# A change to a kernel

A Trainium2 kernel in raw Bass. Each change is traced through the code before it is run; then its result is given, and at the end why.

## The inputs

From the reference program:

~~~python
kernel_name = 'mk_vit_tower_postln_d1_tok_img768_r4_76e0e3'
~~~

The reference program's inputs, by name, type and shape:

~~~text
x: float32 [64, 3, 112, 112]
L0_tok_W: float32 [192, 768]
L0_attn_w_attn: float32 [192, 576]
L0_attn_b_attn: float32 [576]
L0_attn_w_proj: float32 [192, 192]
L0_attn_b_proj: float32 [192]
L0_attn_rel_emb: float32 [511, 16]
L0_ffn_Wg: float32 [8, 192]
L0_ffn_bg: float32 [8]
L0_ffn_Wqkv: float32 [576, 192]
L0_ffn_bqkv: float32 [576]
L0_ffn_Wproj: float32 [192, 192]
L0_ffn_bproj: float32 [192]
L0_ffn_A: float32 [8, 16, 192]
L0_ffn_ba: float32 [8, 16]
L0_ffn_Bm: float32 [8, 576, 16]
L0_ffn_bb: float32 [8, 576]
~~~

## The kernel

This version passes the check below. Parts that the changes do not touch are left out, as marked.

~~~python
from contextlib import ExitStack
import concourse.bass as bass
from concourse import mybir
F32 = mybir.dt.float32
BF16 = mybir.dt.bfloat16
U32 = mybir.dt.uint32
ALU = mybir.AluOpType
ACT = mybir.ActivationFunctionType
AX = mybir.AxisListType
S = 49
T = 2 * S
TILES = 32
TOK = TILES * T
NB = 128
BLOCKS = (TOK + NB - 1) // NB
E = 192
C = 96
H = 12
KX = 6
NE = 8
R = 16
ER = NE * R
PB = 64
# ... lines 24 to 30 stand in the diff
OS = 3
VR = 6
VB = 4
SCALE = 0.25
# ... lines 35 to 41 stand in the diff
def tokens(b):
    return min(NB, TOK - NB * b)
def last_tile(b):
    return (NB * b + tokens(b) - 1) // T
def first_use(b):
    return max(0, -(-(NB * b - T + 1) // T))
def block_of(t):
    return (T * t + T - 1) // NB
CHAINS = [(1, t) for t in range(LEAD)]
# ... lines 51 to 53 left out
SLOT1 = [CHAINS.index((1, t)) for t in range(TILES)]
SLOT2 = [CHAINS.index((2, t)) for t in range(TILES)]
def by_slot(slots):
    return lambda n: [b for b in range(BLOCKS) if slots[b] == n]
START = [SLOT1[first_use(b)] for b in range(BLOCKS)]
DONE1 = [SLOT1[last_tile(b)] + (b == BLOCKS - 1) for b in range(BLOCKS)]
DONE2 = [SLOT2[last_tile(b)] + (b == BLOCKS - 1) for b in range(BLOCKS)]
FIRST = -3
SLOTS = max(DONE2) + 3
WORK = {n: 0.0 for n in range(-9, SLOTS)}
# ... lines 64 to 69 left out
EMBED = [max(FIRST, n - 3) for n in START]
QKV1 = [max(FIRST + 1, n - 2) for n in START]
QKV2 = [max(DONE1[b] + 5, SLOT2[first_use(b)] - 2) for b in range(BLOCKS)]
# ... lines 73 to 76 left out
def window(slots, b):
    if slots is EMBED:
        first, last = max(FIRST, START[b] - 8, QKV1[b] - 4), max(FIRST, QKV1[b] - 1)
    elif slots is QKV1:
        first, last = max(FIRST + 1, START[b] - 5, EMBED[b] + 1), max(FIRST + 1, START[b] - 2)
    else:
        first, last = DONE1[b] + 5, max(DONE1[b] + 5, SLOT2[first_use(b)] - 2)
    first, last = max([first] + slots[b - 1:b]), min([last] + slots[b + 1:b + 2])
    apart = [n for n in range(first, last + 1) if n not in slots[:b] + slots[b + 1:]]
    return apart or range(first, last + 1)
for _ in range(40):
# ... lines 88 to 94 left out
turns = by_slot(QKV1)
out1 = by_slot([n + 2 for n in DONE1])
turns1 = by_slot([n + 3 for n in DONE1])
# ... lines 98 to 100 left out
def moves(t):
    found = []
    for s in range(2):
        at = 0
        while at < S:
            b, row = divmod(T * t + S * s + at, NB)
            k = min(NB - row, S - at)
            found.append((b, row, s, at, k))
            at += k
    return found
def moved(t):
    return 32 * sum(len(moves(u)) for u in range(t % VB, t + 1, VB))
def tiles_from(n, slots):
    return [t for t in range(TILES) if slots[block_of(t)] == n]
def attention(n):
    return CHAINS[n] if 0 <= n < len(CHAINS) else (0, 0)
def pieces(b):
# ... lines 118 to 124 stand in the diff
        def sem(name):
            return ctx.enter_context(nc.semaphore(name))
        ps = ctx.enter_context(nc.psum_tensor("ps", [128, 8, 512], F32))
# ... lines 128 to 134 stand in the diff
        eps_col = sb("eps_col", [128, 1])
# ... lines 136 to 157 stand in the diff
                self.res = [sb(f"res{n}_{u}", [128, E]) for u in range(2)]
                self.st = sb(f"st{n}", [128, 6])
                self.pad = sb(f"pad{n}", [1, 1])
                self.mv = sb(f"mv{n}", [128, BLOCKS, 2])
                self.lnv = sb(f"lnv{n}", [128, BLOCKS])
                self.rstd = sb(f"rstd{n}", [128, BLOCKS])
                self.shift = sb(f"shift{n}", [128, BLOCKS])
                self.qk_done = sem(f"qk_done{n}")
                self.qk_ready = sem(f"qk_ready{n}")
                self.kbd_ready = sem(f"kbd_ready{n}")
                self.v_done = sem(f"v_done{n}")
                self.v_rows = sem(f"v_rows{n}")
                self.v_ready = [sem(f"v_ready{n}_{u}") for u in range(VB)]
# ... lines 171 to 177 left out
                self.ln_ready = sem(f"ln_ready{n}")
        L1 = Layer(1)
        L2 = Layer(2)
# ... lines 181 to 185 left out
        o_sb = [sb(f"o{u}", [128, E]) for u in range(OS)]
        nmax = sb("nmax", [128, BLOCKS])
        ex = sb("ex", [128, NE])
# ... lines 189 to 192 left out
        en = sb("en", [128, NE])
        pick0 = sb("pick0", [128, NE])
        pick1 = sb("pick1", [128, NE])
        comb = sb("comb", [128, 1 + NE])
        hw = sb("hw", [128, ER])
        scores_done = sem("scores_done")
# ... lines 199 to 209 left out
        h_ready = sem("h_ready")
        htr_done = sem("htr_done")
        ht_ready = sem("ht_ready")
# ... lines 213 to 217 left out
        router_step = sem("router_step")
        hw_ready = sem("hw_ready")
        hwtr_done = sem("hwtr_done")
        hwt_ready = sem("hwt_ready")
        x0_loaded = [sem(f"x0_loaded{u}") for u in range(3)]
        tokw_loaded = [sem(f"tokw_loaded{u}") for u in range(3)]
        x_loaded = [sem(f"x_loaded{u}") for u in range(XS)]
# ... lines 225 to 231 stand in the diff
        b2_loaded = sem("b2_loaded")
        p2_loaded = sem("p2_loaded")
        out_stored = [sem(f"out_stored{u}") for u in range(OS)]
        pool_step = sem("pool_step")
        masks_ready = sem("masks_ready")
        ones_ready = sem("ones_ready")
        zeros_ready = sem("zeros_ready")
        block = ctx.enter_context(nc.Block())
        @block.sync
        def _(sp):
            def load_x(b):
                sp.dma_start(xs[:, b % XS], x[b]).then_inc(x_loaded[b % XS], 16)
            for u in range(3):
                sp.dma_start(xs[:, 0, 2 * u:2 * u + 2], x[0, :, 2 * u:2 * u + 2]).then_inc(x0_loaded[u], 16)
# ... lines 246 to 263 stand in the diff
                    for e in range(2):
                        sp.dma_start(L.vbd[t % VB][e * PB + at:e * PB + at + k, s].rearrange("p (u e c) -> p u e c", u=3, e=2)[:, :, e],
                                     L.vrow[b % VR][row:row + k, e * C:(e + 1) * C].rearrange("p (u c) -> p u c", u=3)).then_inc(L.v_ready[t % VB], 16)
            sp.wait_ge(zeros_ready, 2)
            for n in range(FIRST, SLOTS):
                for b in embeds(n):
                    if b + XS < BLOCKS:
                        sp.wait_ge(emb_done, b + 1)
                        load_x(b + XS)
                for t in tiles_from(n - 1, QKV1):
                    place_values(L1, t, SLOT1)
                for t in tiles_from(n - 1, QKV2):
                    place_values(L2, t, SLOT2)
                for b in out2(n):
                    k = tokens(b)
                    sp.wait_ge(L2.ln_ready, b + 1)
                    sp.dma_start(out[first_token(b):first_token(b) + k], o_sb[b % OS][0:k]
                                 ).then_inc(out_stored[b % OS], 16)
            for u in range(OS):
                sp.wait_ge(out_stored[u], 16 * len(range(u, BLOCKS, OS)))
        @block.gpsimd
        def _(pool):
            nc.gpsimd.memset(causal[:], 0.0).then_inc(pool_step, 1)
            pool.wait_ge(pool_step, 1)
            cz = causal[:].rearrange("p (h j) -> p h j", h=6)
            for p0 in (0, PB):
                nc.gpsimd.affine_select(out=cz[p0:p0 + 64], in_=cz[p0:p0 + 64], compare_op=ALU.is_ge, fill=NEG,
                                        base=0, pattern=[[0, 6], [-1, S]], channel_multiplier=1
                                        ).then_inc(pool_step, 1)
            pool.wait_ge(pool_step, 3)
# ... lines 294 to 300 stand in the diff
                L, slot_of = (L1, SLOT1) if layer == 1 else (L2, SLOT2)
# ... lines 302 to 322 stand in the diff
                for b in out2(n):
                    if b >= OS:
# ... lines 325 to 330 stand in the diff
                k = tokens(b)
                if free:
                    pe.wait_ge(*free)
                if b > 0:
                    pe.wait_ge(x_loaded[b % XS], 16 * ((b - 1) // XS + 1 if b % XS == 0 else b // XS + 1))
                for m in range(KX):
# ... lines 337 to 343 stand in the diff
            def transpose_h(b, free):
                k = tokens(b)
                if free:
                    pe.wait_ge(*free)
# ... lines 348 to 367 stand in the diff
                if free:
                    pe.wait_ge(*free)
                for m in range(3):
                    cols = slice(m * 128, (m + 1) * 128)
                    nc.tensor.matmul(ps[:, 4, m * NB:m * NB + k], w2[0:C, 1, cols], h1t[0:C, 1, b % HB2, 0:k],
                                     start=True, stop=False)
                    nc.tensor.matmul(ps[:, 4, m * NB:m * NB + k], w2[:, 0, cols], h1t[:, 0, b % HB2, 0:k],
                                     start=False, stop=False)
                    last = nc.tensor.matmul(ps[:, 4, m * NB:m * NB + k], b2[:, cols], hwt[:, b % HB2, 0:k],
                                            start=False, stop=True)
                last.then_inc(L2.qk_done, 1)
                return L2.qk_ready, b + 1
            def scores(L, t, n):
                if n > 0:
                    pe.wait_ge(sub_ready, n)
                else:
                    pe.wait_ge(masks_ready, 1)
                if L is L1:
                    for half in range(2):
                        rows = slice(64 * half, 64 * half + 64)
                        nc.tensor.matmul(ps[:, half, 0:6 * S], ident2_bf[rows], causal[rows], start=True, stop=False)
                pe.wait_ge(L.kbd_ready, t + 1)
                at = T * t % RING
                for m in range(3):
                    for half in range(2):
                        for s in range(2):
                            last = nc.tensor.matmul(
                                ps[s * PB:s * PB + S, half, m * T:(m + 1) * T],
                                L.q[32 * half:32 * half + 32, m, at + s * S:at + (s + 1) * S],
                                L.kbd[t % 2][32 * half:32 * half + 32, :, m, s * S:(s + 1) * S],
                                start=(L is L2), stop=(L is L2 or m == 2))
                last.then_inc(scores_done, 1)
            def project_v(L, b, parts, free):
                k = tokens(b)
# ... lines 402 to 408 stand in the diff
            def transpose_probs(n):
                pf = probs[n % 2][:].rearrange("p h j -> p (h j)")
                if n > 0:
                    pe.wait_ge(yt_ready, n)
                pe.wait_ge(p_ready, n + 1)
                for half in range(2):
                    for g in range(3):
                        k = (3 * half + g) * 128
                        last = nc.tensor.transpose(ps[0:PP, 2 + half, g * PP:(g + 1) * PP], pf[:, k:k + PP],
                                                   ident[0:PP, 0:PP])
                    last.then_inc(ptr_done[half], 1)
            def weigh_values(L, t, n):
                pe.wait_ge(L.v_ready[t % VB], moved(t))
                values = L.vbd[t % VB][:].rearrange("p s (u c g) -> p s u c g", u=3, g=2)
                for half in range(2):
                    pe.wait_ge(pt_ready[half], n + 1)
                    for s in range(2):
                        for g in range(3):
                            last = nc.tensor.matmul(
                                ps[32 * g:32 * g + 32, 2, half * T + s * S:half * T + (s + 1) * S],
                                values[:, s, (3 * half + g) // 2, :, (3 * half + g) % 2],
                                pt[n % 2][:, 3 * half + g, s * PB:s * PB + S], start=True, stop=True)
                last.then_inc(pv_done, 1)
            def out_project(L, w, b, slot_of, free):
                k, lo = tokens(b), first_token(b)
# ... lines 434 to 441 stand in the diff
                k = tokens(b)
                if free:
# ... lines 444 to 476 stand in the diff
                if layer == 1:
                    scores(L1, t, n)
                if layer == 2:
                    scores(L2, t, n)
                for b in out1(n):
# ... lines 482 to 529 stand in the diff
            for u in range(3):
                act.dma_start(tokw[:, 2 * u:2 * u + 2], tok_w[:, 2 * u:2 * u + 2]).then_inc(tokw_loaded[u], 16)
            act.dma_start(const[:], const_in).then_inc(const_loaded, 16)
# ... lines 533 to 551 stand in the diff
                for slot, at, k in pieces(b):
                    last = nc.scalar.activation(L.q[:, :, slot:slot + k], src[0:64, :, at:at + k], ACT.Copy,
                                                scale=SCALE)
                last.then_inc(L.qk_ready, 1)
            def exponent(n):
# ... lines 557 to 568 stand in the diff
                for half in range(2):
                    act.wait_ge(ptr_done[half], n + 1)
                    nc.scalar.copy(pt[n % 2][:, 3 * half:3 * half + 3, :].rearrange("p g i -> p (g i)"),
                                   ps[0:PP, 2 + half, 0:3 * PP]).then_inc(pt_ready[half], 1)
            def take_y(n, t):
                act.wait_ge(pv_done, n + 1)
                nc.scalar.copy(yt[0:C, :, T * t:T * t + T],
                               ps[0:C, 2, 0:2 * T].rearrange("p (c t) -> p c t", c=2)).then_inc(yt_ready, 1)
            def take_h1(b):
                k, lo = tokens(b), first_token(b)
                act.wait_ge(h1tr_done, b + 1)
# ... lines 580 to 586 stand in the diff
                act.wait_ge(nmax_ready, b + 1)
                nc.scalar.activation(ex[0:k], ps[0:k, 7, ER:ER + NE], ACT.Exp, bias=nmax[0:k, b:b + 1],
                                     accum_out=esum[0:k, 0:1]).then_inc(ex_ready, 1)
# ... lines 590 to 597 stand in the diff
                nc.scalar.activation(L.lnv[0:k, b:b + 1], L.mv[0:k, b, 1:2], ACT.Ln, bias=eps_col[0:k, 0:1]
                                     ).then_inc(L.lnv_ready, 1)
                act.wait_ge(L.lnv_ready, b + 1)
                nc.scalar.activation(L.rstd[0:k, b:b + 1], L.lnv[0:k, b:b + 1], ACT.Exp, scale=-0.5
                                     ).then_inc(L.rstd_ready, 1)
            for n in range(FIRST, SLOTS):
                layer, t = attention(n)
                before, u = attention(n - 1)
                for b in routers(n):
                    router_exp(b)
                for b in turns(n):
# ... lines 609 to 630 stand in the diff
                    take_y(n - 1, u)
                for b in routers(n):
                    take_hw(b)
        @block.vector
        def _(dve):
            nc.vector.memset(probs[0][:], 0.0)
            for u in range(VB):
                last = nc.vector.memset(L1.vbd[u][:], 0.0)
            last.then_inc(zeros_ready, 1)
            nc.vector.memset(probs[1][:], 0.0)
            nc.vector.memset(comb[:], 1.0)
            for u in range(VB):
                last = nc.vector.memset(L2.vbd[u][:], 0.0)
            last.then_inc(zeros_ready, 1)
            nc.vector.memset(yt[C:C + 1, 0, :], 1.0)
# ... lines 646 to 651 stand in the diff
            def spread(a):
                return a[:].rearrange("p (b h) -> p b h", b=2)[:, :, :, None].to_broadcast([PP, 2, 6, S])
            def largest(n):
                dve.wait_ge(scores_done, n + 1)
                nc.vector.tensor_reduce(mx[:].rearrange("p (b h) -> p b h", b=2), score_view, AX.X, ALU.max
                                        ).then_inc(mx_ready, 1)
            def subtract(n):
                dve.wait_ge(mx_ready, n + 1)
                if n >= 2:
# ... lines 661 to 666 stand in the diff
                                        ).then_inc(sum_ready, 1)
            def invert_sums(n):
                dve.wait_ge(sum_ready, n + 1)
                nc.vector.reciprocal(rsum[:], psum[:]).then_inc(rsum_ready, 1)
            def scale_probs(n):
                dve.wait_ge(rsum_ready, n + 1)
                nc.vector.tensor_tensor(probs_view(n), probs_view(n), spread(rsum), ALU.mult).then_inc(p_ready, 1)
            def add_residual(L, b):
                k = tokens(b)
# ... lines 676 to 682 stand in the diff
                dve.wait_ge(L.res_ready, b + 1)
                nc.vector.bn_stats(L.st[0:k], L.res[b % 2][0:k]).then_inc(L.st_ready, 1)
            def ln_aggregate(L, b):
                k = tokens(b)
                dve.wait_ge(L.st_ready, b + 1)
                nc.vector.memset(L.pad[:], 0.0)
                nc.vector.bn_aggr(L.mv[0:k, b, :], L.st[0:k]).then_inc(L.mv_ready, 1)
            def router_max(b):
                k = tokens(b)
                dve.wait_ge(route_done, b + 1)
                nc.vector.tensor_reduce(nmax[0:k, b:b + 1], ps[0:k, 7, ER:ER + NE], AX.X, ALU.max,
                                        negate=True).then_inc(nmax_ready, 1)
            def combine(b):
                k = tokens(b)
                if b > 0:
                    dve.wait_ge(hwtr_done, b)
# ... lines 699 to 707 left out
                nc.vector.scalar_tensor_tensor(out=pick1[0:k], in0=iota8[0:k], scalar=idx8[0:k, 1:2], in1=en[0:k],
                                               op0=ALU.is_equal, op1=ALU.mult).then_inc(router_step, 1)
                dve.wait_ge(router_step, 4 * b + 3)
                nc.vector.tensor_tensor(comb[0:k, 1:1 + NE], pick0[0:k], pick1[0:k], ALU.add).then_inc(router_step, 1)
                dve.wait_ge(router_step, 4 * b + 4)
                nc.vector.tensor_tensor(
# ... lines 714 to 720 stand in the diff
                if layer:
                    largest(n)
                    subtract(n)
                for b in out1(n):
                    add_residual(L1, b)
                for b in out2(n):
                    add_residual(L2, b)
                for b in out1(n):
                    ln_stats(L1, b)
                for b in out2(n):
                    ln_stats(L2, b)
                for b in routers(n):
                    combine(b)
                for b in out1(n):
                    ln_aggregate(L1, b)
                for b in out2(n):
                    ln_aggregate(L2, b)
                if layer:
# ... lines 739 to 744 stand in the diff
_OUT = ((64, 49, 192), 'float32')
def kernel(**inputs):
    import numpy as _np
    import concourse.bacc as _bacc
    from concourse import mybir as _mybir
    from concourse.bass_utils import run_bass_kernel_spmd as _run
    a = {name: _np.asarray(inputs[name]) for name in _INS}
    def zeros(*shape):
        return _np.zeros(shape, _np.float32)
    x = a['x'].reshape(64, 3, 7, 16, 7, 16).transpose(1, 3, 5, 0, 2, 4).reshape(KX, 128, TOK)
    px = zeros(KX, 128, BLOCKS * NB)
    px[:, :, :TOK] = x
    px = px.reshape(KX, 128, BLOCKS, NB).transpose(2, 1, 0, 3)
    tokw = a['L0_tok_W'].T.reshape(KX, 128, E).transpose(1, 0, 2)
# ... lines 759 to 780 stand in the diff
    p1[0:C] = a['L0_attn_w_proj'].reshape(2, C, E).transpose(1, 0, 2)
    p1[C, 0] = a['L0_attn_b_proj']
    p2 = zeros(C + 1, 2, E)
    p2[0:C] = a['L0_ffn_Wproj'].T.reshape(2, C, E).transpose(1, 0, 2)
    p2[C, 0] = a['L0_ffn_bproj']
    lora = zeros(C + 1, 2, ER + NE)
    lora[0:C, :, 0:ER] = a['L0_ffn_A'].reshape(ER, E).T.reshape(2, C, ER).transpose(1, 0, 2)
    lora[0:C, :, ER:] = a['L0_ffn_Wg'].T.reshape(2, C, NE).transpose(1, 0, 2)
    lora[C, 0, 0:ER] = a['L0_ffn_ba'].reshape(ER)
    lora[C, 0, ER:] = a['L0_ffn_bg']
    w2 = zeros(C + 1 + NE, 2, 3 * E)
    w2[0:C] = a['L0_ffn_Wqkv'].T[:, order].reshape(2, C, 3 * E).transpose(1, 0, 2)
    w2[C, 0] = a['L0_ffn_bqkv'][order]
    w2[C + 1:, 0] = a['L0_ffn_bb'][:, order]
# ... lines 795 to 801 stand in the diff
        args.append(nc.dram_tensor(f"in_{name}", laid.shape, _mybir.dt.from_np(laid.dtype),
                                   kind="ExternalInput").ap())
    args.append(nc.dram_tensor("out_0", (TOK, E), _mybir.dt.from_np(_np.dtype(_OUT[1])), kind="ExternalOutput").ap())
    build(nc, *args)
    r = _run(nc, [arrays], core_ids=[0])
    return r.results[0]["out_0"].reshape(_OUT[0])
~~~

## The check

Each version is built for the chip and then run in the instruction-level simulator with its race detector on. The run must end, and the outputs must be finite and agree with the reference within bounds. A version can fail by a data race, a semaphore race, a deadlock, NaN or inf, wrong values, a read of memory that it has not written, or a refusal by the build. The simulator fills memory that was never written with NaN and refuses most reads of bytes that still belong to an earlier tile.

## Change 1, to the kernel above

~~~diff
--- before.py
+++ after.py
@@ -24,7 +24,7 @@
 PP = PB + S
 HB = 3
 HB2 = 8
-TAIL = 64 + S + 1
+AW = NB + S - 1
 RING = 6 * T
 LEAD = 8
 XS = 5
@@ -35,7 +35,6 @@
 LORA_SCALE = 2.0
 EPS = 1e-5
 NEG = -1e30
-POS = 4 * NB
 V0 = 384
 def first_token(b):
     return NB * b
@@ -118,7 +117,7 @@
     slot, n = first_token(b) % RING, tokens(b)
     head = min(n, RING - slot)
     return [(slot, 0, head)] + ([(0, head, n - head)] if n > head else [])
-def build(nc, x, tok_w, w1a_in, w1b_in, pos_in, const_in, p1_in, lora_in, w2_in, b2_in, p2_in, out):
+def build(nc, x, tok_w, w1a_in, w1b_in, add1_in, const_in, p1_in, lora_in, w2_in, b2_in, p2_in, out):
     with ExitStack() as ctx:
         def sb(name, shape, dt=F32):
             return ctx.enter_context(nc.sbuf_tensor(name, shape, dt))
@@ -128,7 +127,7 @@
         const = sb("const", [128, 266])
         ident = const[:, 0:128]
         ident2 = const[:, 128:256]
-        kmask = const[0:64, 256:258]
+        kmask = const[:, 256:258]
         iota8 = const[:, 258:266]
         ident2_bf = sb("ident2_bf", [128, 128], BF16)
         causal = sb("causal", [128, 6 * S], BF16)
@@ -136,22 +135,30 @@
         xs = sb("xs", [128, XS, KX, NB])
         tokw = sb("tokw", [128, KX, E])
         w1a = sb("w1a", [128, 3 * E])
-        w1b = sb("w1b", [128, 3 * E])
+        w1b = sb("w1b", [128, V0 - 256 + E])
+        add1 = sb("add1", [128, 3 * AW + 3 + E])
+        qk_add = add1[:, 0:3 * AW].rearrange("p (m n) -> p m n", m=3)
+        qk_bias = add1[:, 3 * AW:3 * AW + 3]
+        v_add = add1[:, 3 * AW + 3:3 * AW + 3 + E]
         p1 = sb("p1", [C + 1, 2, E])
         lora = sb("lora", [C + 1, 2, ER + NE])
         w2 = sb("w2", [C + 1 + NE, 2, 3 * E])
         b2 = sb("b2", [ER, 3 * E])
         p2 = sb("p2", [C + 1, 2, E])
         h = sb("h", [128, BLOCKS, E])
-        ht0 = sb("ht0", [128, HB, NB])
-        tail = sb("tail", [128, TOK])
+        ht0 = sb("ht0", [128, HB, 2, NB])
         yt = sb("yt", [C + 1, 2, TOK])
         h1t = sb("h1t", [C + 1 + NE, 2, HB2, NB])
         hwt = sb("hwt", [ER, HB2, NB])
+        qk1 = sb("qk1", [128, 3, RING])
         class Layer:
             def __init__(self, n):
-                self.q = sb(f"q{n}", [64, 3, RING])
-                self.k = sb(f"k{n}", [64, 3, RING])
+                if n == 1:
+                    self.q, self.k, self.mask, self.scale = qk1[0:64], qk1[64:128], kmask[64:128], SCALE
+                else:
+                    self.q = sb(f"q{n}", [64, 3, RING])
+                    self.k = sb(f"k{n}", [64, 3, RING])
+                    self.mask, self.scale = kmask[0:64], 1.0
                 self.kbd = [sb(f"kbd{n}_{u}", [64, 2, 3, T]) for u in range(2)]
                 self.vrow = [sb(f"vrow{n}_{u}", [128, E]) for u in range(VR)]
                 self.vbd = [sb(f"vbd{n}_{u}", [PP, 2, E]) for u in range(VB)]
@@ -225,7 +232,9 @@
         const_loaded = sem("const_loaded")
         w1a_loaded = sem("w1a_loaded")
         w1b_loaded = sem("w1b_loaded")
-        pos_loaded = [sem(f"pos_loaded{u}") for u in range(2)]
+        add1_loaded = sem("add1_loaded")
+        add1_ready = sem("add1_ready")
+        v1_ready = sem("v1_ready")
         p1_loaded = sem("p1_loaded")
         lora_loaded = sem("lora_loaded")
         w2_loaded = sem("w2_loaded")
@@ -246,18 +255,17 @@
             load_x(1)
             sp.dma_start(w1a[:], w1a_in).then_inc(w1a_loaded, 16)
             sp.dma_start(w1b[:], w1b_in).then_inc(w1b_loaded, 16)
-            sp.dma_start(tail[64:128, 0:POS], pos_in[:, 0:POS]).then_inc(pos_loaded[0], 16)
+            sp.dma_start(add1[:], add1_in).then_inc(add1_loaded, 16)
             load_x(2)
             load_x(3)
             sp.dma_start(p1[:], p1_in).then_inc(p1_loaded, 16)
-            sp.dma_start(tail[64:128, POS:TOK], pos_in[:, POS:TOK]).then_inc(pos_loaded[1], 16)
             sp.dma_start(lora[:], lora_in).then_inc(lora_loaded, 16)
             load_x(4)
             sp.dma_start(w2[:], w2_in).then_inc(w2_loaded, 16)
             sp.dma_start(b2[:], b2_in).then_inc(b2_loaded, 16)
             sp.dma_start(p2[:], p2_in).then_inc(p2_loaded, 16)
             def place_values(L, t, slot_of):
-                sp.wait_ge(L.v_rows, block_of(t) + 1)
+                sp.wait_ge(v1_ready if L is L1 else L.v_rows, block_of(t) + 1)
                 if t >= VB:
                     sp.wait_ge(pv_done, slot_of[t - VB] + 1)
                 for b, row, s, at, k in moves(t):
@@ -294,7 +302,10 @@
             nc.gpsimd.memset(eps_col[:], EPS)
             pool.wait_ge(const_loaded, 16)
             nc.gpsimd.tensor_copy(ident2_bf[:], ident2).then_inc(masks_ready, 1)
+            upper = masks_ready, 1
+            moved_k = masks_ready, 1
             def block_diagonal(n):
+                nonlocal moved_k
                 layer, t = attention(n)
                 if not layer:
                     return
@@ -302,21 +313,40 @@
                 pool.wait_ge(L.qk_ready, block_of(t) + 1)
                 if t >= 2:
                     pool.wait_ge(scores_done, slot_of[t - 2] + 1)
+                if L is L1:
+                    pool.wait_ge(*upper)
                 at = T * t % RING
                 for e in range(2):
-                    last = nc.gpsimd.tensor_scalar(L.kbd[t % 2][:, e], L.k[:, :, at:at + T], kmask[:, e:e + 1], 1.0,
+                    last = nc.gpsimd.tensor_scalar(L.kbd[t % 2][:, e], L.k[:, :, at:at + T], L.mask[:, e:e + 1], L.scale,
                                                    ALU.mult, ALU.mult)
                 last.then_inc(L.kbd_ready, 1)
+                if L is L1:
+                    moved_k = L1.kbd_ready, t + 1
             def normalise(L, b, to):
-                k = tokens(b)
+                nonlocal upper
+                k = tokens(b)
+                pool.wait_ge(*moved_k)
                 pool.wait_ge(L.rstd_ready, b + 1)
                 nc.gpsimd.tensor_scalar(L.shift[0:k, b:b + 1], L.mv[0:k, b, 0:1], L.rstd[0:k, b:b + 1], -1.0,
                                         ALU.mult, ALU.mult).then_inc(L.shift_ready, 1)
                 pool.wait_ge(L.shift_ready, b + 1)
                 nc.gpsimd.tensor_scalar(to, L.res[b % 2][0:k], L.rstd[0:k, b:b + 1], L.shift[0:k, b:b + 1],
                                         ALU.mult, ALU.add).then_inc(L.ln_ready, 1)
-            block_diagonal(0)
-            block_diagonal(1)
+                upper = L.ln_ready, b + 1
+            def bias_values(b):
+                nonlocal upper
+                k = tokens(b)
+                if b == 0:
+                    pool.wait_ge(add1_loaded, 16)
+                pool.wait_ge(*moved_k)
+                pool.wait_ge(L1.v_rows, b + 1)
+                nc.gpsimd.tensor_tensor(L1.vrow[b % VR][0:k], L1.vrow[b % VR][0:k], v_add[0:k], ALU.add
+                                        ).then_inc(v1_ready, 1)
+                upper = v1_ready, b + 1
+            for n in (-2, -1):
+                block_diagonal(n + 2)
+                for b in turns(n):
+                    bias_values(b)
             for n in range(SLOTS):
                 for b in out1(n):
                     normalise(L1, b, h[0:tokens(b), b, :])
@@ -325,6 +355,8 @@
                         pool.wait_ge(out_stored[b % OS], 16 * (b // OS))
                     normalise(L2, b, o_sb[b % OS][0:tokens(b)])
                 block_diagonal(n + 2)
+                for b in turns(n):
+                    bias_values(b)
         @block.tensor
         def _(pe):
             def embed(b, free):
@@ -337,7 +369,7 @@
                     if b == 0 and m % 2 == 0:
                         pe.wait_ge(x0_loaded[m // 2], 16)
                         pe.wait_ge(tokw_loaded[m // 2], 16)
-                    last = nc.tensor.matmul(ps[0:k, 5, 0:E], xs[:, b % XS, m, 0:k], tokw[:, m, :],
+                    last = nc.tensor.matmul(ps[0:k, 7, 0:E], xs[:, b % XS, m, 0:k], tokw[:, m, :],
                                             start=(m == 0), stop=(m == KX - 1))
                 last.then_inc(emb_done, 1)
                 return h_ready, b + 1
@@ -348,20 +380,27 @@
                 pe.wait_ge(h_ready, b + 1)
                 if b == 0:
                     pe.wait_ge(const_loaded, 16)
-                nc.tensor.transpose(ps[:, 6, 0:k], h[0:k, b, 0:128], ident[0:k, 0:k])
-                nc.tensor.transpose(ps[0:64, 6, 128:128 + k], h[0:k, b, 128:E], ident[0:k, 0:k]
-                                    ).then_inc(htr_done, 1)
+                nc.tensor.transpose(ps[:, 5, 0:k], h[0:k, b, 0:128], ident[0:k, 0:k])
+                nc.tensor.transpose(ps[0:64, 5, NB:NB + k], h[0:k, b, 128:E], ident[0:k, 0:k]).then_inc(htr_done, 1)
                 return ht_ready, b + 1
-            def project_qk1(b, free):
-                k, lo = tokens(b), first_token(b)
-                if free:
-                    pe.wait_ge(*free)
+            def project_qkv1(b, *free):
+                k = tokens(b)
+                for emptied in free:
+                    if emptied:
+                        pe.wait_ge(*emptied)
+                features, rest = ht0[:, b % HB, 0, :], ht0[:, b % HB, 1, :]
+                def chunk(m):
+                    return ps[:, 4:6, :].rearrange("p b n -> p (b n)")[:, 256 + m * NB:256 + m * NB + k]
+                values = ps[:, 5, NB:NB + E]
                 for m in range(3):
-                    nc.tensor.matmul(ps[:, 4, m * NB:m * NB + k], w1a[:, m * 128:(m + 1) * 128],
-                                     ht0[:, b % HB, 0:k], start=True, stop=False)
-                    last = nc.tensor.matmul(ps[:, 4, m * NB:m * NB + k], w1b[0:TAIL, m * 128:(m + 1) * 128],
-                                            tail[0:TAIL, lo:lo + k], start=False, stop=True)
-                last.then_inc(L1.qk_done, 1)
+                    nc.tensor.matmul(chunk(m), w1a[:, m * NB:(m + 1) * NB], features[:, 0:k], start=(m != 1), stop=False)
+                nc.tensor.matmul(values, features, w1a[:, V0:V0 + E], start=False, stop=False)
+                nc.tensor.matmul(chunk(0), w1b[0:64, 0:NB], rest[0:64][:, 0:k], start=False, stop=False)
+                nc.tensor.matmul(chunk(2), w1b[64:128, 0:NB], rest[64:128][:, 0:k], start=False, stop=False)
+                nc.tensor.matmul(chunk(1), w1b[0:64, NB:2 * NB], rest[0:64][:, 0:k], start=False, stop=True
+                                 ).then_inc(L1.qk_done, 1)
+                nc.tensor.matmul(values, rest[64:128], w1b[64:128, NB:NB + E], start=False, stop=True
+                                 ).then_inc(L1.v_done, 1)
                 return L1.qk_ready, b + 1
             def project_qk2(b, free):
                 k, lo = tokens(b), first_token(b)
@@ -402,7 +441,7 @@
                 if free:
                     pe.wait_ge(*free)
                 for m, (src, w) in enumerate(parts):
-                    last = nc.tensor.matmul(ps[0:k, 6, 0:E], src[:, 0:k], w[:, V0:V0 + E],
+                    last = nc.tensor.matmul(ps[0:k, 5, 0:E], src[:, 0:k], w[:, V0:V0 + E],
                                             start=(m == 0), stop=(m == len(parts) - 1))
                 last.then_inc(L.v_done, 1)
                 return L.v_rows, b + 1
@@ -434,8 +473,8 @@
                 if free:
                     pe.wait_ge(*free)
                 pe.wait_ge(yt_ready, slot_of[last_tile(b)] + 1)
-                nc.tensor.matmul(ps[0:k, 5, 0:E], yt[0:C, 1, lo:lo + k], w[0:C, 1, :], start=True, stop=False)
-                nc.tensor.matmul(ps[0:k, 5, 0:E], yt[:, 0, lo:lo + k], w[:, 0, :], start=False, stop=True
+                nc.tensor.matmul(ps[0:k, 6, 0:E], yt[0:C, 1, lo:lo + k], w[0:C, 1, :], start=True, stop=False)
+                nc.tensor.matmul(ps[0:k, 6, 0:E], yt[:, 0, lo:lo + k], w[:, 0, :], start=False, stop=True
                                  ).then_inc(L.proj_done, 1)
                 return L.res_ready, b + 1
             def transpose_h1(b, free):
@@ -444,33 +483,32 @@
                     pe.wait_ge(*free)
                 pe.wait_ge(L1.ln_ready, b + 1)
                 for c in range(2):
-                    last = nc.tensor.transpose(ps[0:C, 4, c * NB:c * NB + k], h[0:k, b, c * C:(c + 1) * C],
+                    last = nc.tensor.transpose(ps[0:C, 6, c * NB:c * NB + k], h[0:k, b, c * C:(c + 1) * C],
                                                ident[0:k, 0:k])
                 last.then_inc(h1tr_done, 1)
                 return h1t_ready, b + 1
-            def route(b):
+            def route(b, free):
                 k, lo = tokens(b), first_token(b)
-                if b > 0:
-                    pe.wait_ge(hwt_ready, b)
+                if free:
+                    pe.wait_ge(*free)
                 pe.wait_ge(h1t_ready, b + 1)
                 nc.tensor.matmul(ps[0:k, 7, 0:ER + NE], h1t[0:C, 1, b % HB2, 0:k], lora[0:C, 1, :],
                                  start=True, stop=False)
                 nc.tensor.matmul(ps[0:k, 7, 0:ER + NE], h1t[0:C + 1, 0, b % HB2, 0:k], lora[:, 0, :],
                                  start=False, stop=True).then_inc(route_done, 1)
-            def transpose_hw(b):
-                k = tokens(b)
+                return hw_ready, b + 1
+            def transpose_hw(b, free):
+                k = tokens(b)
+                if free:
+                    pe.wait_ge(*free)
                 pe.wait_ge(hw_ready, b + 1)
-                nc.tensor.transpose(ps[0:1 + NE, 7, 128:128 + k], comb[0:k], ident[0:k, 0:k])
-                nc.tensor.transpose(ps[0:ER, 7, 0:k], hw[0:k], ident[0:k, 0:k]).then_inc(hwtr_done, 1)
-            def values1(b):
-                lo = first_token(b)
-                return [(ht0[:, b % HB], w1a[:]), (tail[0:TAIL, lo:lo + tokens(b)], w1b[0:TAIL])]
+                nc.tensor.transpose(ps[0:1 + NE, 6, 128:128 + k], comb[0:k], ident[0:k, 0:k])
+                nc.tensor.transpose(ps[0:ER, 6, 0:k], hw[0:k], ident[0:k, 0:k]).then_inc(hwtr_done, 1)
+                return hwt_ready, b + 1
             def values2(b):
                 return [(h1t[0:C, 1, b % HB2], w2[0:C, 1, :]), (h1t[:, 0, b % HB2], w2[:, 0, :]),
                         (hwt[:, b % HB2], b2[:])]
-            bank4 = None
-            bank5 = None
-            bank6 = None
+            bank4 = bank5 = bank6 = bank7 = None
             for n in range(FIRST, SLOTS):
                 layer, t = attention(n)
                 before, u = attention(n - 1)
@@ -482,48 +520,44 @@
                     if b == 0:
                         pe.wait_ge(p1_loaded, 16)
                         pe.wait_ge(ones_ready, 1)
-                    bank5 = out_project(L1, p1, b, SLOT1, bank5)
+                    bank6 = out_project(L1, p1, b, SLOT1, bank6)
                 for b in out2(n):
                     if b == 0:
                         pe.wait_ge(p2_loaded, 16)
-                    bank5 = out_project(L2, p2, b, SLOT2, bank5)
+                    bank6 = out_project(L2, p2, b, SLOT2, bank6)
                 for b in turns(n):
-                    bank6 = transpose_h(b, bank6)
+                    bank5 = transpose_h(b, bank5)
                 if before:
                     if n == 1:
                         pe.wait_ge(zeros_ready, 2)
                     transpose_probs(n - 1)
-                for b in turns1(n):
-                    bank4 = transpose_h1(b, bank4)
                 for b in qkv2s(n):
                     pe.wait_ge(hwt_ready, b + 1)
                     if b == 0:
                         pe.wait_ge(w2_loaded, 16)
                         pe.wait_ge(b2_loaded, 16)
-                    bank6 = project_v(L2, b, values2(b), bank6)
+                    bank5 = project_v(L2, b, values2(b), bank5)
                     bank4 = project_qk2(b, bank4)
                 for b in turns(n):
                     pe.wait_ge(ht_ready, b + 1)
                     if b == 0:
                         pe.wait_ge(w1a_loaded, 16)
                         pe.wait_ge(w1b_loaded, 16)
-                        pe.wait_ge(pos_loaded[0], 16)
-                    if first_token(b) + tokens(b) > POS >= first_token(b):
-                        pe.wait_ge(pos_loaded[1], 16)
-                    bank6 = project_v(L1, b, values1(b), bank6)
-                    bank4 = project_qk1(b, bank4)
+                    bank4 = bank5 = project_qkv1(b, bank4, bank5)
+                for b in turns1(n):
+                    bank6 = transpose_h1(b, bank6)
                 for b in embeds(n):
-                    bank5 = embed(b, bank5)
+                    bank7 = embed(b, bank7)
                 if before == 1:
                     weigh_values(L1, u, n - 1)
                 if before == 2:
                     weigh_values(L2, u, n - 1)
                 for b in routers(n):
-                    transpose_hw(b)
+                    bank6 = transpose_hw(b, bank6)
                 for b in turns1(n):
                     if b == 0:
                         pe.wait_ge(lora_loaded, 16)
-                    route(b)
+                    bank7 = route(b, bank7)
         @block.scalar
         def _(act):
             nc.scalar.preload_act_table_set("natural_log_exp_and_others")
@@ -533,19 +567,22 @@
             def take_h(b):
                 k = tokens(b)
                 act.wait_ge(emb_done, b + 1)
-                nc.scalar.copy(h[0:k, b, :], ps[0:k, 5, 0:E]).then_inc(h_ready, 1)
+                nc.scalar.copy(h[0:k, b, :], ps[0:k, 7, 0:E]).then_inc(h_ready, 1)
             def take_ht(b):
-                k, lo = tokens(b), first_token(b)
+                k = tokens(b)
                 act.wait_ge(htr_done, b + 1)
                 if b >= HB:
-                    act.wait_ge(L1.qk_done, b - HB + 1)
-                nc.scalar.copy(ht0[:, b % HB, 0:k], ps[:, 6, 0:k])
-                nc.scalar.copy(tail[0:64, lo:lo + k], ps[0:64, 6, 128:128 + k]).then_inc(ht_ready, 1)
-            def take_qk(L, b, slot_of):
+                    act.wait_ge(L1.v_done, b - HB + 1)
+                nc.scalar.copy(ht0[:, b % HB, 0, 0:k], ps[:, 5, 0:k])
+                for p0 in (0, 64):
+                    last = nc.scalar.copy(ht0[p0:p0 + 64, b % HB, 1, 0:k], ps[0:64, 5, NB:NB + k])
+                last.then_inc(ht_ready, 1)
+            def take_qk2(b):
+                L = L2
                 act.wait_ge(L.qk_done, b + 1)
                 gone = last_tile(b) - RING // T
                 if gone >= 0:
-                    act.wait_ge(scores_done, slot_of[gone] + 1)
+                    act.wait_ge(scores_done, SLOT2[gone] + 1)
                 src = ps[:, 4, 0:3 * NB].rearrange("p (m n) -> p m n", m=3)
                 for slot, at, k in pieces(b):
                     nc.scalar.copy(L.k[:, :, slot:slot + k], src[64:128, :, at:at + k])
@@ -557,12 +594,12 @@
                 act.wait_ge(sub_ready, n + 1)
                 p = probs[n % 2][:, :, 0:S]
                 nc.scalar.activation(p, p, ACT.Exp).then_inc(exp_ready, 1)
-            def take_v(L, b, slot_of):
+            def take_v(L, b, at, slot_of):
                 k = tokens(b)
                 act.wait_ge(L.v_done, b + 1)
                 if b >= VR:
                     act.wait_ge(pv_done, slot_of[last_tile(b - VR)] + 1)
-                nc.scalar.copy(L.vrow[b % VR][0:k], ps[0:k, 6, 0:E]).then_inc(L.v_rows, 1)
+                nc.scalar.copy(L.vrow[b % VR][0:k], ps[0:k, 5, at:at + E]).then_inc(L.v_rows, 1)
             def take_pt(n):
                 if n >= 2:
                     act.wait_ge(pv_done, n - 1)
@@ -580,7 +617,7 @@
                 if b >= HB2:
                     act.wait_ge(L2.qk_done, b - HB2 + 1)
                 nc.scalar.copy(h1t[0:C, :, b % HB2, 0:k],
-                               ps[0:C, 4, 0:2 * NB].rearrange("p (c t) -> p c t", c=2)[:, :, 0:k]
+                               ps[0:C, 6, 0:2 * NB].rearrange("p (c t) -> p c t", c=2)[:, :, 0:k]
                                ).then_inc(h1t_ready, 1)
             def router_exp(b):
                 k = tokens(b)
@@ -590,8 +627,8 @@
             def take_hw(b):
                 k, lo = tokens(b), first_token(b)
                 act.wait_ge(hwtr_done, b + 1)
-                nc.scalar.copy(h1t[C:C + 1 + NE, 0, b % HB2, 0:k], ps[0:1 + NE, 7, 128:128 + k])
-                nc.scalar.copy(hwt[:, b % HB2, 0:k], ps[0:ER, 7, 0:k]).then_inc(hwt_ready, 1)
+                nc.scalar.copy(h1t[C:C + 1 + NE, 0, b % HB2, 0:k], ps[0:1 + NE, 6, 128:128 + k])
+                nc.scalar.copy(hwt[:, b % HB2, 0:k], ps[0:ER, 6, 0:k]).then_inc(hwt_ready, 1)
             def inverse_deviation(L, b):
                 k = tokens(b)
                 act.wait_ge(L.mv_ready, b + 1)
@@ -609,22 +646,21 @@
                     take_ht(b)
                 if before:
                     take_pt(n - 1)
-                for b in turns1(n):
-                    take_h1(b)
                 if n == 0:
                     act.wait_ge(masks_ready, 1)
                 if layer:
                     exponent(n)
                 for b in qkv2s(n):
-                    take_v(L2, b, SLOT2)
-                    take_qk(L2, b, SLOT2)
+                    take_v(L2, b, 0, SLOT2)
+                    take_qk2(b)
                 for b in out1(n):
                     inverse_deviation(L1, b)
                 for b in out2(n):
                     inverse_deviation(L2, b)
                 for b in turns(n):
-                    take_v(L1, b, SLOT1)
-                    take_qk(L1, b, SLOT1)
+                    take_v(L1, b, NB, SLOT1)
+                for b in turns1(n):
+                    take_h1(b)
                 for b in embeds(n):
                     take_h(b)
                 if before:
@@ -646,6 +682,10 @@
             nc.vector.memset(h1t[C:C + 1 + NE, 0], 1.0).then_inc(ones_ready, 1)
             dve.wait_ge(zeros_ready, 2)
             dve.wait_ge(const_loaded, 16)
+            dve.wait_ge(add1_loaded, 16)
+            nc.vector.tensor_tensor(qk_add, qk_add, qk_bias[:, :, None].to_broadcast([128, 3, AW]), ALU.add
+                                    ).then_inc(add1_ready, 1)
+            dve.wait_ge(add1_ready, 1)
             score_view = ps[0:PP, 0:2, 0:6 * S].rearrange("p b (h j) -> p b h j", j=S)
             def probs_view(n):
                 return probs[n % 2][:].rearrange("p (b h) j -> p b h j", b=2)[:, :, :, 0:S]
@@ -661,6 +701,18 @@
                     dve.wait_ge(ptr_done[1], n - 1)
                 nc.vector.tensor_tensor(probs_view(n), score_view, spread(mx), ALU.subtract
                                         ).then_inc(sub_ready, 1)
+            def take_qk1(b):
+                dve.wait_ge(L1.qk_done, b + 1)
+                dve.wait_ge(L1.v_rows, b + 1)
+                gone = last_tile(b) - RING // T
+                if gone >= 0:
+                    dve.wait_ge(scores_done, SLOT1[gone] + 1)
+                src = ps[:, 4:6, :].rearrange("p b n -> p (b n)")[:, 256:256 + 3 * NB].rearrange("p (m n) -> p m n", m=3)
+                place = first_token(b) % S
+                for slot, at, k in pieces(b):
+                    last = nc.vector.tensor_tensor(qk1[:, :, slot:slot + k], src[:, :, at:at + k],
+                                                   qk_add[:, :, place + at:place + at + k], ALU.add)
+                last.then_inc(L1.qk_ready, 1)
             def sum_probs(n):
                 dve.wait_ge(exp_ready, n + 1)
                 nc.vector.tensor_reduce(psum[:].rearrange("p (b h) -> p b h", b=2), probs_view(n), AX.X, ALU.add
@@ -676,7 +728,7 @@
                 dve.wait_ge(L.proj_done, b + 1)
                 if b >= 2:
                     dve.wait_ge(L.ln_ready, b - 1)
-                nc.vector.tensor_tensor(L.res[b % 2][0:k], ps[0:k, 5, 0:E], h[0:k, b, :], ALU.add
+                nc.vector.tensor_tensor(L.res[b % 2][0:k], ps[0:k, 6, 0:E], h[0:k, b, :], ALU.add
                                         ).then_inc(L.res_ready, 1)
             def ln_stats(L, b):
                 k = tokens(b)
@@ -714,7 +766,7 @@
                     hw[0:k].rearrange("p (e r) -> p e r", e=NE),
                     ps[0:k, 7, 0:ER].rearrange("p (e r) -> p e r", e=NE),
                     comb[0:k, 1:1 + NE][:, :, None].to_broadcast([k, NE, R]), ALU.mult).then_inc(hw_ready, 1)
-            for n in range(SLOTS):
+            for n in range(FIRST, SLOTS):
                 layer, t = attention(n)
                 for b in routers(n):
                     router_max(b)
@@ -739,6 +791,8 @@
                     sum_probs(n)
                     invert_sums(n)
                     scale_probs(n)
+                for b in turns(n):
+                    take_qk1(b)
 _INS = ['x', 'L0_tok_W', 'L0_attn_w_attn', 'L0_attn_b_attn', 'L0_attn_w_proj', 'L0_attn_b_proj', 'L0_attn_rel_emb',
         'L0_ffn_Wg', 'L0_ffn_bg', 'L0_ffn_Wqkv', 'L0_ffn_bqkv', 'L0_ffn_Wproj', 'L0_ffn_bproj', 'L0_ffn_A',
         'L0_ffn_ba', 'L0_ffn_Bm', 'L0_ffn_bb']
@@ -759,22 +813,24 @@
     qk = [[(6 * r + 2 * m + e) * 16 + d for r in range(2) for e in range(2) for d in range(16)] for m in range(3)]
     order = [part * E + col for m in range(3) for part in range(2) for col in qk[m]]
     order += [2 * E + (4 * u + 2 * g + e) * 16 + d for e in range(2) for u in range(3) for d in range(16) for g in range(2)]
-    is_k = [part for m in range(3) for part in range(2) for _ in range(64)]
     order = _np.array(order)
-    k_cols = _np.flatnonzero(_np.array(is_k) == 1)
     wa = a['L0_attn_w_attn'][:, order]
     w1a = wa[0:128]
-    w1b = zeros(128, 3 * E)
-    w1b[0:64] = wa[128:E]
-    w1b[65:64 + S, k_cols] = _np.tile(a['L0_attn_rel_emb'][0:S - 1], (1, len(k_cols) // 16))
-    w1b[64 + S] = a['L0_attn_b_attn'][order]
-    pos = zeros(64, TOK)
-    pos[0:S] = _np.tile(_np.eye(S, dtype=_np.float32), (1, TOK // S))
-    pos[S] = 1.0
+    w1b = zeros(128, V0 - 256 + E)
+    w1b[0:64, 0:256] = wa[128:E, 0:256]
+    w1b[64:128] = wa[128:E, 256:]
+    add1 = zeros(128, 3 * AW + 3 + E)
+    add1[:, 3 * AW:3 * AW + 3] = a['L0_attn_b_attn'][order[0:V0]].reshape(3, 128).T
+    rel = zeros(S, 16)
+    rel[1:] = a['L0_attn_rel_emb'][0:S - 1]
+    places = rel[_np.arange(AW) % S].T
+    for m in range(3):
+        add1[64:128, m * AW:(m + 1) * AW] = _np.tile(places, (4, 1))
+    add1[:, 3 * AW + 3:] = a['L0_attn_b_attn'][order[V0:]]
     const = zeros(128, 266)
     const[:, 0:128] = _np.eye(128, dtype=_np.float32)
     const[:, 128:256] = _np.tile(_np.eye(64, dtype=_np.float32), (2, 2))
-    for p in range(64):
+    for p in range(128):
         const[p, 256 + p // 16 % 2] = 1.0
     const[:, 258:266] = _np.arange(NE, dtype=_np.float32)
     p1 = zeros(C + 1, 2, E)
@@ -795,7 +851,7 @@
     b2 = a['L0_ffn_Bm'].transpose(0, 2, 1).reshape(ER, 3 * E)[:, order]
     nc = _bacc.Bacc("TRN2", target_bir_lowering=False, num_devices=1)
     arrays, args = {}, []
-    for name, laid in (('x', px), ('tokw', tokw), ('w1a', w1a), ('w1b', w1b), ('pos', pos), ('const', const),
+    for name, laid in (('x', px), ('tokw', tokw), ('w1a', w1a), ('w1b', w1b), ('add1', add1), ('const', const),
                        ('p1', p1), ('lora', lora), ('w2', w2), ('b2', b2), ('p2', p2)):
         laid = _np.ascontiguousarray(laid, dtype=_np.float32)
         arrays[f"in_{name}"] = laid
~~~

### Trace

**Step 1. Inventory, in diff order.**
- Constants: `TAIL` and `POS` go; `AW` = 128+49-1 = 176. `build` takes `add1_in`. `kmask` covers 128 partitions.
- Buffers: `w1b` has 320 columns, `add1` 723. `tail` goes, `ht0` gains a half, and `qk1` [128,3,588] holds layer 1's q and k.
- Semaphores: `add1_loaded`, `add1_ready`, `v1_ready` come; `pos_loaded` goes.
- SP: one `add1` load; `place_values` waits on `v1_ready` for L1.
- Pool: `upper`, `moved_k`, `bias_values`; layer 1's k moves from partitions 64–127 to 0–63 and is scaled.
- PE: embed moves to bank 7; h transposes and values to bank 5; output projection and the h1 and hw transposes to bank 6; `project_qkv1` fills banks 4 and 5.
- ACT: `take_ht` writes two halves, `take_qk2` serves L2 only, `take_h1` comes later.
- DVE: bias preparation, `take_qk1`, loop from `FIRST`.
- Host: `w1b`, `add1`, and mask rows for all 128 partitions.

**Step 2. Space and shapes.** In words per partition: `tail` -3136, `ht0` +384, `w1b` -256, `add1` +723, q/k -3528+1764. The total falls. `w1b[64:128] = wa[128:E, 256:]` is 320 columns: 0:128 feed chunk 2, 128:320 the values. `w1b[0:64, 0:256]` feeds chunks 0 and 1. These match the matmul slices.

**Step 3. Bias and position values.** `place = first_token(b) % S` is at most 48, so `place + at + k` ≤ 176 = `AW`. Column `place+j` holds `rel[(place+j) % 49]`, the token's position; `rel[0]` is zero, as the old row 64 was. k occupies rows 64–127 of each chunk, 16 features repeated four times, as `tile(places, (4, 1))` lays them. `qk_bias` takes `order[0:384]` reshaped to (3,128). Is the 0.25 lost? q is now unscaled, but k gets `L.scale` = 0.25 beside the mask; the product is unchanged, and L2 still scales q and uses 1.0.

**Step 4. Written bits in `project_qkv1`.** Flat columns 256+128m put chunks 0 and 1 at bank 4, columns 256–511, and chunk 2 at bank 5, columns 0–127; values take bank 5, columns 128–319. Chunk 0's start clears bank 4 on all quadrants, so chunk 1's `start=False` overwrites. Chunk 2's start clears bank 5, including bits left by the h transposes, before the values write. No later start in either bank breaks a partial sum. By the Trainium skill's PSUM page this is the legal form with disjoint columns.

**Step 5. Row tiles.** Do K=64 matmuls in rows 0–63 and 64–127 meet in one bank? Chunk 0 (low rows) writes bank 4, chunk 2 (high) bank 5, chunk 1 (low) bank 4, values (high) bank 5. Neighbours on different row tiles always use different banks. The preceding full-row values matmul shares rows with chunk 2.

**Step 6. Partial last block.** b=24 has k=64. Values use all 128 columns of `features` and `rest[64:128]`; slot 0's columns 64–127 hold block 21's finite data. `take_v` reads only 0:64. Nothing unwritten is read.

**Step 7. Banks 4 and 5 handed on.** `take_v` waits `v_done`; `take_qk1` waits `qk_done` and `v_rows`, so ACT has left bank 5 before DVE reads across both banks. PE's next use waits `L1.qk_ready, b+1`, which implies both reads. After `transpose_h`, bank 5's wait is `ht_ready`; an intervening `project_v(L2)` waits it and returns `v_rows`, and `project_qkv1` waits both bank conditions. `take_qk1` has one PSUM and one SBUF input, all starting at partition 0: legal.

**Step 8. Banks 6 and 7.** Bank 6 passes through `res_ready`, `h1t_ready`, `hwt_ready`, each after its reader. Bank 7 passes through `h_ready` and `hw_ready`; `hw_ready` comes with combine's read of `ps[..., 7, 0:ER]`. Part of combine is left out, so its wait on the exponential is not printed; the change leaves it alone. The removed `hwt_ready` wait in `route` guarded the hw transposes, which are now in bank 6.

**Step 9. Buffer reuse.** `ht0`: block 3 waits `v_done` ≥ 1, the increment on the last reader of block 0; the skill's TensorE page gives matmul completion in program order. `qk1`: `take_qk1` waits `scores_done` for tile `last_tile-6`; those scores waited for `kbd_ready`, so Pool's read is over too. `vrow`: ACT waits `pv_done` for the last tile of b-6, which follows the DMA, which followed `v1_ready`.

**Step 10. Pool.** `block_diagonal` for L1 reads k and mask at 64, writes `kbd` at 0. k comes from DVE (`qk_ready`), mask from DMA (`const_loaded`). Could another core's stale write matter? The skill's GPSIMD page requires a semaphore when different cores touch the data; `upper` and `moved_k` wait on completed Pool increments on both sides of the move. Both are already issued, so neither can block for ever. `bias_values` reads the untouched part of `add1`, after `add1_loaded`; DVE changes only columns 0–527.

**Step 11. Start of the loops.** QKV1 slots start at -2. Pool covers -2 and -1 explicitly, DVE starts at -3. Pool's `block_diagonal(0)` waits `qk_ready` 1, from DVE's slot -2, which needs only PE and ACT. `block_diagonal(1)` needs block 1, due by slot -1. SP waits `zeros_ready` 2, signalled before DVE waits on `add1_loaded`; that load is issued earlier on SP. No circle.

**Step 12. Middle and late slots.** At slot n, DVE reaches `take_qk1` after `subtract(n)` and `scale_probs(n)`. A block spans at most three tiles, so its `gone` tile is at most first_use-4; with QKV1 at START-5 the needed scores lie in slot n+1 at latest. PE can issue them: `sub_ready` n+1 is given, and `kbd` for n+1 came from Pool's slot n-1. Embed now waits `hw_ready` from combine(n), which precedes `take_qk1` and depends on ACT's early `router_exp`. Later `take_h1` matches PE's later `transpose_h1`, before `take_h` and `take_y`.
Could ACT's `take_v`, waiting on `pv_done`, block PE before `weigh_values(n-1)`? `take_pt(n-1)` precedes it, and PE's transposes and embed do not need that `take_v`. Two turns in one slot would chain, but the old values projection chained on `v_rows` likewise. The final assignment of slots is partly left out and unchanged.

**Step 13. Weighing.** No fault follows from the printed lines. The riskiest new access is DVE's read across banks 4 and 5 while ACT also takes values from bank 5; `dve.wait_ge(L1.v_rows, b + 1)` closes it, and the returned `L1.qk_ready` closes PE's rewrite. Residual risk lies in the partition-moving Pool operation and the unseen slot tuning. The forecast is a pass.

Verdict before the run: it passes the check (chance of passing: 83 in 100).

### Result

The version passed the check.

## Why change 1 passed

A near version failed with a data race:

~~~text
RaceCondition: Serialization hazard (Pool instruction with Q7 core 4 reading SBUF partitions 64-79 then Pool instruction with Q7 core 0 reading SBUF partitions 64-79): the earlier instruction is Pool instruction #10 and engine Pool is only synchronized with Pool instructions through #8 when the current instruction issues; two Q7 cores both reading, or both writing, the same 16 SBUF partitions at the same time can corrupt data and hang the Pool engine (seen on trn2 hardware). Make the Pool engine wait for the earlier instruction's completion before it issues the current one.
Earlier instruction:
[cut]
~~~

From that version to this one (the hunks that bear on the fault; one other is left out):

~~~diff
--- before.py
+++ after.py
@@ -303,5 +303,8 @@
             pool.wait_ge(const_loaded, 16)
             nc.gpsimd.tensor_copy(ident2_bf[:], ident2).then_inc(masks_ready, 1)
+            upper = masks_ready, 1
+            moved_k = masks_ready, 1
             def block_diagonal(n):
+                nonlocal moved_k
                 layer, t = attention(n)
                 if not layer:
@@ -311,4 +314,6 @@
                 if t >= 2:
                     pool.wait_ge(scores_done, slot_of[t - 2] + 1)
+                if L is L1:
+                    pool.wait_ge(*upper)
                 at = T * t % RING
                 for e in range(2):
@@ -316,6 +321,10 @@
                                                    ALU.mult, ALU.mult)
                 last.then_inc(L.kbd_ready, 1)
+                if L is L1:
+                    moved_k = L1.kbd_ready, t + 1
             def normalise(L, b, to):
-                k = tokens(b)
+                nonlocal upper
+                k = tokens(b)
+                pool.wait_ge(*moved_k)
                 pool.wait_ge(L.rstd_ready, b + 1)
                 nc.gpsimd.tensor_scalar(L.shift[0:k, b:b + 1], L.mv[0:k, b, 0:1], L.rstd[0:k, b:b + 1], -1.0,
@@ -324,11 +333,15 @@
                 nc.gpsimd.tensor_scalar(to, L.res[b % 2][0:k], L.rstd[0:k, b:b + 1], L.shift[0:k, b:b + 1],
                                         ALU.mult, ALU.add).then_inc(L.ln_ready, 1)
+                upper = L.ln_ready, b + 1
             def bias_values(b):
+                nonlocal upper
                 k = tokens(b)
                 if b == 0:
                     pool.wait_ge(add1_loaded, 16)
+                pool.wait_ge(*moved_k)
                 pool.wait_ge(L1.v_rows, b + 1)
                 nc.gpsimd.tensor_tensor(L1.vrow[b % VR][0:k], L1.vrow[b % VR][0:k], v_add[0:k], ALU.add
                                         ).then_inc(v1_ready, 1)
+                upper = v1_ready, b + 1
             for n in (-2, -1):
                 block_diagonal(n + 2)
~~~

The weakest place is Pool's change of core map. `block_diagonal` for layer 1 now reads `qk1[64:128]` and `kmask[64:128]`, so its core 0 reads partitions 64-79. The `ident2_bf` copy, `bias_values` and full-width `normalise` start at partition 0, so there core 4 reads 64-79.

The message states the deciding rule: two Q7 cores must not both read, or both write, the same 16 partitions at once. The near version issued such a pair, core 4 first and core 0 second, with Pool synchronized only through #8 while #10 could still run. That order points to a start-0 instruction followed by layer 1's `block_diagonal`. The message does not name the pair. The first such pair in the printed order is the `ident2_bf` copy, which reads all 128 partitions of `const`, and `block_diagonal(0)`. The numbers fit it: the last Pool work awaited before it is the second `affine_select`, and the copy comes two Pool instructions later, as #10 does after #8. `bias_values` followed by the next `block_diagonal` is a later pair of the same kind.

In this version `upper` holds the last completion count of a start-0 instruction, and `pool.wait_ge(*upper)` stands before the lowered reads. For the opposite order, `moved_k = L1.kbd_ready, t + 1` with `pool.wait_ge(*moved_k)` makes the start-0 instructions wait for the lowered ones. Before the first layer 1 read, `upper` is `masks_ready, 1`, the completion of the `ident2_bf` copy.

The skill's GPSIMD page explains why queue order is not enough: the cores run on independently. It warns only of reading what another core wrote. The rule on two reads comes from the message.

On a chip. No chip run of this version is shown, and a pass in the simulator leaves that open.

The trace in hindsight. The forecast was right. Step 10 decided it: it found the move from 64 to 0 and named `upper` and `moved_k` as waits on both sides, but for a narrower hazard.

Step 10 is false in "requires a semaphore when different cores touch the data": the GPSIMD page says this only of a read of partitions that a different core wrote in the preceding instruction. The fault prevented is two cores reading the same 16 partitions, with no stale value needed.

The pass settles, in the simulator, step 13's doubt about the partition-moving Pool operation and the slot tuning. Step 12 rested in part on the left-out slot assignment, and step 8 on a left-out part of `combine`.

To carry over. When a Pool operand is moved to another start partition, list the neighbouring Pool instructions whose operands start elsewhere and that also read, or also write, some of the same 16 partitions, and check for a completion wait or an explicit drain in both orders, even where both only read and the tensors differ.
